# A change to a kernel

A Trainium2 kernel in raw Bass. Each change is traced through the code before it is run; then its result is given, and at the end why.

## The inputs

The reference program's inputs, by name, type and shape:

~~~text
x: float32 [2, 512, 1024]
ctx_4096: float32 [2, 1024, 1024]
L0_attn_attn_qkvw: float32 [1024, 3072]
L0_attn_attn_qkvb: float32 [3072]
L0_attn_attn_ow: float32 [1024, 1024]
L0_attn_attn_ob: float32 [1024]
L0_xattn_x1_scale: float32 [1]
L0_xattn_x1_zp: float32 [1]
L0_xattn_x2_scale: float32 [1]
L0_xattn_x2_zp: float32 [1]
L0_ffn_W_base: float32 [1024, 1024]
L0_ffn_b_base: float32 [1024]
L0_ffn_W_router: float32 [8, 1024]
L0_ffn_A: float32 [8, 16, 1024]
L0_ffn_B: float32 [8, 1024, 16]
~~~

## The kernel

This version passes the check below. Parts that the changes do not touch are left out, as marked.

~~~python
import concourse.bass as bass
from concourse import mybir
from concourse.alu_op_type import AluOpType as ALU
from contextlib import ExitStack
def decoder_layer(nc, xT, x, wqkv, qkvb, ow, ob, ctx_in, scales, wbT, bb, art, bt, out):
    f32, f32r, bf16, u32 = mybir.dt.float32, mybir.dt.float32r, mybir.dt.bfloat16, mybir.dt.uint32
    ACT = mybir.ActivationFunctionType
    AX = mybir.AxisListType.X
    P = 128
    H = x.shape[1]
    TOK = x.shape[0]
    NB = ctx_in.shape[0]
    S = TOK // NB
    KT = H // P
    HD = 32
    HPG = P // HD
    G = H // P
    QT = S // P
    NS = HPG * QT
    UNITS = G * NB
    SM_SCALE = float(HD) ** -0.5
    NE = 8
    ER = art.shape[2] - NE
    R = ER // NE
    SCALING = 32.0 / R
    EPS = 1e-5
    QMAX = 255.0
    MAGIC = 1.5 * 2.0 ** 23
    PACK_HI2, PACK_LO, SHIFT = HD, 2 * HD, 3 * HD
    NT = TOK // P
    PACK_INC = 6 * 16
    es = ExitStack()
    with es:
        KB = 1024
        base = 16512
        def at(name, off, shape, dt):
            return nc.alloc_sbuf_tensor_at(name, shape, dt, offset=base + int(off * KB))
        big_hi = at("big_hi", 0, [P, KT, H], f32r)
        big_lo = at("big_lo", 32, [P, KT, H], f32r)
        big_raw = at("big_raw", 32, [P, KT, H], f32)
        w_hi = at("w_hi", 64, [P, 3, KT, P], f32r)
        w_lo = at("w_lo", 76, [P, 3, KT, P], f32r)
        w_raw = at("w_raw", 88, [P, 3, KT, P], f32)
# ... lines 44 to 48 left out
        kp = at("kp", 124, [P, 2, HPG, S], f32r)
# ... lines 50 to 59 left out
        bias = at("bias", 191.875, [P, G, 3], f32)
# ... lines 61 to 64 left out
        sc = at("sc", 206.0625, [P, 12], f32)
# ... lines 66 to 98 left out
        banks = [es.enter_context(nc.psum_tensor(f"bank{i}", [P, 512], f32)) for i in range(8)]
        PROJ0, PROJ1, MAX0, ST0, CTX, LSUM = 0, 1, 2, 4, 6, 7
        ctx_d = nc.dram_tensor("ctx_scratch", [H, TOK], f32).ap()
        c2_d = nc.dram_tensor("c2_scratch", [NB * KT, P, H], bf16).ap()
        x2_d = nc.dram_tensor("x2_scratch", [TOK, H], f32).ap()
        ctx_v = ctx_d.rearrange("(k p) t -> p k t", p=P)
        ctx_tiles = ctx_in.rearrange("b (k p) n -> (b k) p n", p=P)
        names = """x_hi_ok x_lo_ok const_in w_in w_hi_ok w_split proj_done hi_ok lo_ok vT_ok vt_mm v_ok
        max_mm rowmax m_mm m_hi_ok m_ok shift_in st_mm exp_ok pool_sum psum_ok pv_mm l_mm recip_ok ctx_ok
        ctx_out const_ok idb_ok ctxq_in ctxq_1 ctxq_2 ctxq_ok c2_out ow_hi ow_lo wb_in const_w
        cs_mm corr_ok sc_ok
        cx_hi_ok cx_lo_ok cx7_in cx7_hi cx7_lo xr_ok a_half a_mm r1_half r1_ok st1 mv1 ve1 rstd1 nm1 x1_ok qp1 qp2 c1_ok tr_mm c1T_ok
        rs_mm b_mm k1 kc_ok x1c_ok t_ok r2_ok st2 mv2 ve2 rstd2 nm2 x2_ok
        bt_in bt_hi_ok bt_ok art_in wb_hi wb_lo_even wb_lo_odd xt_mm xt_ok xthi_ok xtlo_ok h_mm rv1 rv2 rv3 re_ok
        rw1 rw2 rw3 rw4 rw5 comb_ok hw_ok hwt_mm hwthi_ok hwtlo_ok c_mm xb_ok r3_ok st3 mv3 ve3 rstd3 nm3
        o_ok passed minus_ok""".split()
        sem = {n: es.enter_context(nc.semaphore(n)) for n in names}
        big_in = [[es.enter_context(nc.semaphore(f"big_in{b}_{k}")) for k in range(KT)] for b in range(NB)]
        c2_in = [es.enter_context(nc.semaphore(f"c2_in{b}")) for b in range(NB)]
        w_first = [es.enter_context(nc.semaphore(f"w_first{n}")) for n in range(3)]
        by_parity = {n: [es.enter_context(nc.semaphore(f"{n}_{q}")) for q in range(2)]
                     for n in ("a_in", "xr_in", "x2_in", "x2_out", "o_out")}
        packed = [es.enter_context(nc.semaphore(f"packed{j}")) for j in range(HPG)]
        block = es.enter_context(nc.Block())
        def steps_of(eng, step):
            step(0, 0, 0)
# ... lines 125 to 132 left out
        def stages(s):
            if not isinstance(s, int):
                return True, True, True
            return s < UNITS, 1 <= s <= UNITS, s >= 2
        def divides(s):
            return not isinstance(s, int) or s >= 3
        def wait_alone(eng, semaphore, value):
            eng.wait_ge(semaphore, value)
            eng.sem_inc(sem["passed"], 1)
        def bank(i, lo=0, hi=512):
            return banks[i][:, lo:hi]
        @block.sync
        def _(sp):
            wq_v = wqkv.rearrange("g p a k c -> g p (a k c)")
            sp.dma_start(w_raw[:, 0], wqkv[0, :, 0]).then_inc(w_first[0], 16)
            for b in range(NB):
                for k in range(KT):
                    sp.dma_start(big_raw[:, k, b * S:(b + 1) * S], xT[k * P:(k + 1) * P, b * S:(b + 1) * S]).then_inc(big_in[b][k], 16)
                    if b == 0 and k == 1:
                        sp.dma_start(bias[:, :, :], qkvb).then_inc(sem["const_in"], 16)
                        for n in range(4):
                            sp.dma_start(sc[:, n:n + 1], scales[n].rearrange("(a n) -> a n", a=1).to_broadcast([P, 1])).then_inc(sem["const_in"], 16)
                for n in (1, 2) if b == 0 else ():
                    sp.dma_start(w_raw[:, n], wqkv[0, :, n]).then_inc(w_first[n], 16)
            sp.dma_start(ob_sb[:, :], ob.rearrange("(a n) -> a n", a=1).to_broadcast([P, H])).then_inc(sem["const_w"], 16)
            def pack(s, par, j, which):
                rows = slice(j * HD, (j + 1) * HD)
                if which == "q":
                    parts = ((qp, 0, q_hi), (qp, PACK_HI2, q_lo), (qp, PACK_LO, q_hi))
                else:
                    parts = ((kp, 0, k_hi), (kp, PACK_HI2, k_hi), (kp, PACK_LO, k_lo))
                if not isinstance(s, int) or s >= 2:
                    sp.wait_ge(sem["st_mm"], NS * (s - 2) + QT * (j + 1))
                for dst, row, src in parts:
                    sp.dma_start(dst[row:row + HD, par, j, :].bitcast(f32), src[rows, :].bitcast(f32)).then_inc(packed[j], 16)
            def load_ow(h, projected):
                sp.wait_ge(sem["proj_done"], projected)
                for k in range(KT):
                    sp.dma_start(big_raw[:, k, h * S:(h + 1) * S], ow[k * P:(k + 1) * P, h * S:(h + 1) * S]).then_inc(big_in[h][k], 16)
            def load_c2(b):
                sp.wait_ge(sem["c2_out"], 16 * KT * (b + 1))
                sp.dma_start(c2[:, b], c2_d[b * KT:(b + 1) * KT].rearrange("k p n -> p k n")).then_inc(c2_in[b], 16)
            def store_context(u, q, gu):
                wait_alone(sp, sem["ctx_ok"], u + 1)
                sp.dma_start(ctx_d[bass.ds(gu * P, P), q * S:(q + 1) * S], ctxs[:, :]).then_inc(sem["ctx_out"], 16)
            def step(s, par, g):
                proj, maxima, finish = stages(s)
                if proj:
                    if not isinstance(s, int) or s >= 1:
                        wait_alone(sp, sem["ctxq_ok"], s)
                    sp.dma_start(c_raw[:, :], ctx_tiles[bass.ds(s, 1)].rearrange("a p n -> (a p) n")).then_inc(sem["ctxq_in"], 16)
                if proj and par == 0 and (not isinstance(s, int) or s < UNITS - 2):
                    wait_alone(sp, sem["w_split"], 3 * (g + 1))
                    sp.dma_start(w_raw[:].rearrange("p a k c -> p (a k c)"), wq_v[bass.ds(g + 1, 1)].rearrange("a p n -> (a p) n")).then_inc(sem["w_in"], 16)
                if divides(s) and (not isinstance(s, int) or s <= UNITS):
                    store_context(s - 3, 1 - par, g - 2 + par)
                if isinstance(s, int) and s == UNITS - 1:
                    load_ow(0, 3 * s)
                if proj:
                    sp.wait_ge(sem["lo_ok"], 2 * s + 1)
                    pack(s, par, 0, "q")
                    pack(s, par, 1, "q")
                    sp.wait_ge(sem["lo_ok"], 2 * s + 2)
                    pack(s, par, 0, "k")
                    pack(s, par, 1, "k")
                    pack(s, par, 2, "q")
                if maxima:
                    sp.wait_ge(sem["m_ok"], s)
                    for half in range(2):
                        sp.dma_start(qp[SHIFT + half:SHIFT + half + 1, 1 - par, :, :].rearrange("a j (t q) -> a (j t) q", q=P).bitcast(f32),
                                     m_row[:, half, :].bitcast(f32)).then_inc(sem["shift_in"], 16)
                if isinstance(s, int) and s == UNITS - 1:
                    sp.wait_ge(sem["proj_done"], 3 * UNITS)
                    load_c2(0)
                if proj:
                    pack(s, par, 2, "k")
                    pack(s, par, 3, "q")
                    pack(s, par, 3, "k")
                if proj:
                    wait_alone(sp, sem["ctxq_ok"], s + 1)
                    sp.dma_start(c2_d[bass.ds(s, 1)].rearrange("a p n -> (a p) n"), c_q[:, :]).then_inc(sem["c2_out"], 16)
            step(0, 0, 0)
            step(1, 1, 0)
# ... lines 216 to 233 left out
            def store_x2(m, par, i):
                wait_alone(sp, sem["x2_ok"], m + 1)
                sp.dma_start(x2_d[bass.ds(par * S + i * P, P), :], qtmp[:, par, :]).then_inc(by_parity["x2_out"][par], 16)
            def load_first_tile(q):
                sp.dma_start(cx_raw[:, q, 0:KT - 1], ctx_v[:, 0:KT - 1, q * S:q * S + P]).then_inc(by_parity["a_in"][q], 16)
            def load_last_group(q):
                sp.wait_ge(sem["ctx_ok"], UNITS - 1 + q)
                sp.dma_start(cx_raw[:, q, KT - 1, :], ctxs[:, 0:P]).then_inc(sem["cx7_in"], 16)
# ... lines 242 to 256 left out
            def load_wb(k):
                sp.dma_start(wb_raw[:, bass.ds(k, 1), :].rearrange("p a n -> p (a n)"), wbT[bass.ds(k * P, P), :]).then_inc(sem["wb_in"], 16)
# ... lines 259 to 291 left out
            def store(n, par, i):
                wait_alone(sp, sem["o_ok"], n + 1)
                sp.dma_start(out[bass.ds(par * S + i * P, P), :], r3[:, par, :]).then_inc(by_parity["o_out"][par], 16)
# ... lines 295 to 313 left out
        def _(pe):
# ... lines 315 to 319 left out
            def row_sums(u):
                pe.wait_ge(sem["psum_ok"], HPG * (u + 1))
                if not isinstance(u, int) or u + 2 <= UNITS:
                    pe.wait_ge(sem["m_ok"], u + 2)
                else:
                    pe.wait_ge(sem["recip_ok"], u)
                for j in range(HPG):
                    mm = nc.tensor.matmul(banks[LSUM][j * HD:(j + 1) * HD, :], ones[:, :], psumk[:, j, :],
                                          start=True, stop=True, skip_group_check=True)
                mm.then_inc(sem["l_mm"], 1)
            def step(s, par, g):
# ... lines 331 to 333 left out
                def transpose_v():
                    pe.wait_ge(sem["vT_ok"], s)
                    pe.wait_ge(sem["lo_ok"], 2 * s)
                    if isinstance(s, int) and s == 1:
                        pe.wait_ge(sem["const_ok"], 1)
                    for t in range(QT):
                        mm = nc.tensor.transpose(bank(PROJ0, t * P, (t + 1) * P), vT[:, t * P:(t + 1) * P], ident[:, :])
                    mm.then_inc(sem["vt_mm"], 1)
                def project(n):
                    piece, k = n // KT, n % KT
                    dst = bank(PROJ1 if piece != 1 else PROJ0)
                    if k == 0:
                        pe.wait_ge(sem["w_split"], 3 * g + piece + 1)
                        if piece == 0 and not first:
                            pe.wait_ge(sem["vT_ok"], s)
                        if piece == 1 and not first:
                            pe.wait_ge(sem["v_ok"], s)
                        if piece == 2:
                            pe.wait_ge(sem["lo_ok"], 2 * s + 1)
                    if isinstance(s, int) and s < NB and piece == 0:
                        pe.wait_ge(sem["x_lo_ok"], s * KT + k + 1)
                    mm = split_mm(dst, (w_hi[:, piece, k, :], w_lo[:, piece, k, :]),
                                  (big_hi[:, k, cols], big_lo[:, k, cols]), k, KT - 1)
                    if k == KT - 1:
                        mm.then_inc(sem["proj_done"], 1)
                def score(n):
                    j, t = n // QT, n % QT
                    if t == 0:
                        pe.wait_ge(packed[j], PACK_INC * s)
                    if n >= 2:
                        pe.wait_ge(sem["rowmax"], NS * (s - 1) + n - 1)
                    nc.tensor.matmul(bank(MAX0 + n % 2), qp[0:SHIFT, 1 - par, j, t * P:(t + 1) * P],
                                     kp[0:SHIFT, 1 - par, j, :], start=True, stop=True).then_inc(sem["max_mm"], 1)
                def maxima_to_rows():
                    pe.wait_ge(sem["rowmax"], NS * s)
                    if not isinstance(s, int) or s >= 3:
                        pe.wait_ge(sem["recip_ok"], s - 2)
                    nc.tensor.transpose(banks[LSUM][0:NS, 0:P], m_col[:, :], ident[:, :]).then_inc(sem["m_mm"], 1)
                def score_t(n):
                    j, t = n // QT, n % QT
                    if n == 0:
                        pe.wait_ge(sem["shift_in"], 32 * (s - 1))
                        if isinstance(s, int) and s == 2:
                            pe.wait_ge(sem["minus_ok"], 1)
                    if n >= 2:
                        pe.wait_ge(sem["exp_ok"], NS * (s - 2) + n - 1)
                    nc.tensor.matmul(bank(ST0 + n % 2), kp[0:SHIFT + 2, par, j, t * P:(t + 1) * P],
                                     qp[0:SHIFT + 2, par, j, :], start=True, stop=True).then_inc(sem["st_mm"], 1)
                def context():
                    pe.wait_ge(sem["v_ok"], s - 1)
                    if divides(s):
                        pe.wait_ge(sem["ctx_ok"], s - 2)
                    for t in range(QT):
                        pe.wait_ge(sem["exp_ok"], NS * (s - 1) - QT + t + 1)
                        for j in range(HPG):
                            mm = nc.tensor.matmul(banks[CTX][j * HD:(j + 1) * HD, :], v_nat[:, par, t, j * HD:(j + 1) * HD],
                                                  probs[:, j, t, :], start=(t == 0), stop=(t == QT - 1), skip_group_check=True)
                    mm.then_inc(sem["pv_mm"], 1)
                def last_steps():
                    for n in range(NS):
                        if maxima:
                            score(n)
                            if n == 1:
                                row_sums(s - 3)
                        score_t(n)
                        if maxima and n == 4:
                            pe.wait_ge(sem["v_ok"], UNITS)
                            pe.wait_ge(c2_in[0], 16)
                        if maxima and n >= 4:
                            for m in range((n - 4) * 4 // 3, (n - 3) * 4 // 3):
                                column_sums(0, m)
                        if not maxima:
                            if n == 0:
                                pe.wait_ge(c2_in[1], 16)
                            column_sums(1, n)
                    if maxima:
                        maxima_to_rows()
                    context()
                    if maxima:
                        row_sums(s - 2)
                if maxima:
                    transpose_v()
                if not proj:
                    last_steps()
                    return
                done = 0
# ... lines 420 to 439 left out
            FIRST_SCORE = 11
# ... lines 441 to 543 left out
            def last_step(n, par, i, more):
                hidden(n)
                base(n, par, 0)
                if more:
                    transpose_x2(n + 1, 1 - par, i + par)
                transpose_hw(n)
                if isinstance(n, int) and n == 0:
                    transpose_c1(NT - 1)
                base(n, par, 1)
                experts(n, par)
                if isinstance(n, int) and n == 0:
                    context_product(NT - 1, 1)
# ... lines 556 to 559 left out
                last_step(2 * i, 0, i, True)
                last_step(2 * i + 1, 1, i, True)
            last_step(NT - 2, 0, NT // 2 - 1, True)
            last_step(NT - 1, 1, NT // 2 - 1, False)
        @block.scalar
        def _(act):
            def split_x(b):
                cols = slice(b * S, (b + 1) * S)
                for k in range(KT):
                    act.wait_ge(big_in[b][k], 16)
                    nc.scalar.activation(big_hi[:, k, cols], big_raw[:, k, cols], ACT.Identity).then_inc(sem["x_hi_ok"], 1)
            split_x(0)
            act.wait_ge(sem["const_in"], 16 * 5)
            def round_ow(h, k):
                cols = slice(h * S, (h + 1) * S)
                act.wait_ge(big_in[h][k], 32)
                nc.scalar.activation(big_hi[:, k, cols], big_raw[:, k, cols], ACT.Identity).then_inc(sem["ow_hi"], 1)
            def step(s, par, g):
                proj, maxima, finish = stages(s)
                prev = not isinstance(s, int) or s >= 1
                for i in range(NS):
                    j, t = i // QT, i % QT
                    if finish:
                        act.wait_ge(sem["st_mm"], NS * (s - 2) + i + 1)
                        if t == 0 and (not isinstance(s, int) or s >= 3):
                            if j == 0:
                                act.wait_ge(sem["pv_mm"], s - 2)
                            act.wait_ge(sem["psum_ok"], HPG * (s - 3) + j + 1)
                        nc.scalar.activation(probs[:, j, t, :], bank(ST0 + i % 2), ACT.Exp, scale=SM_SCALE).then_inc(sem["exp_ok"], 1)
                    if proj and i in (4, 10):
                        piece = 0 if i == 4 else 1
                        wait_alone(act, sem["proj_done"], 3 * s + piece + 1)
                        if prev:
                            for h in range(HPG):
                                wait_alone(act, packed[h], PACK_INC * s)
                        nc.scalar.activation((q_hi, k_hi)[piece][:, :], bank(PROJ1 if piece == 0 else PROJ0), ACT.Identity,
                                             bias=bias[:, bass.ds(g, 1), piece:piece + 1].rearrange("p a b -> p (a b)")).then_inc(sem["hi_ok"], 1)
                    if isinstance(s, int) and s == UNITS - 1 and i % 2:
                        round_ow(0, i // 2)
                    if isinstance(s, int) and s == UNITS + 1 and i == 8:
                        split_last_group(0)
                if isinstance(s, int) and s == 0:
                    split_x(1)
                if proj:
                    act.wait_ge(sem["proj_done"], 3 * s + 3)
                    if prev:
                        wait_alone(act, sem["vt_mm"], s)
                    nc.scalar.activation(vT[:, :], bank(PROJ1), ACT.Identity,
                                         bias=bias[:, bass.ds(g, 1), 2:3].rearrange("p a b -> p (a b)")).then_inc(sem["vT_ok"], 1)
            step(0, 0, 0)
            step(1, 1, 0)
# ... lines 611 to 613 left out
                step(2 * g, 0, g)
                step(2 * g + 1, 1, g)
            step(UNITS - 2, 0, G - 1)
            step(UNITS - 1, 1, G - 1)
            step(UNITS, 0, G)
            def split_first_tile(q):
                act.wait_ge(by_parity["a_in"][q], 16)
                nc.scalar.activation(cx_hi[q][:, 0:KT - 1].rearrange("p k c -> p (k c)"),
                                     cx_raw[:, q, 0:KT - 1].rearrange("p k c -> p (k c)"), ACT.Identity).then_inc(sem["cx_hi_ok"], 1)
            def split_last_group(q):
                act.wait_ge(sem["cx7_in"], 16 * (q + 1))
                nc.scalar.activation(cx_hi[q][:, KT - 1, :], cx_raw[:, q, KT - 1, :], ACT.Identity).then_inc(sem["cx7_hi"], 1)
            act.wait_ge(sem["st_mm"], NS * (UNITS - 1))
            split_first_tile(0)
            step(UNITS + 1, 1, G)
            def split_cx(n, par, i):
                act.wait_ge(by_parity["a_in"][par], 16 * (i + 1))
                if not isinstance(n, int) or n >= 2:
                    act.wait_ge(sem["a_mm"], n - 1)
                nc.scalar.activation(cx_hi[par][:].rearrange("p k c -> p (k c)"), cx_raw[:, par].rearrange("p k c -> p (k c)"), ACT.Identity).then_inc(sem["cx_hi_ok"], 1)
            def copy_c1T(m, q):
                act.wait_ge(sem["tr_mm"], m + 1)
                nc.scalar.activation(c1T[:, q].rearrange("p k c -> p (k c)"), banks[4][:, :].bitcast(bf16), ACT.Copy).then_inc(sem["c1T_ok"], 1)
# ... lines 637 to 643 left out
            def normalise(row, dst, r, wait, done, n):
                act.wait_ge(sem[wait], n + 1)
                nc.scalar.activation(dst, r, ACT.Identity, scale=mv[:, row, 2:3], bias=mv[:, row, 3:4]).then_inc(sem[done], 1)
            def round_wb(h, k):
                cols = slice(h * 512, (h + 1) * 512)
                nc.scalar.activation(big_hi[:, k, cols], wb_raw[:, k, cols], ACT.Identity).then_inc(sem["wb_hi"], 1)
# ... lines 650 to 657 left out
            def exp_logits(n):
                act.wait_ge(sem["rv3"], n + 1)
                nc.scalar.activation(rt[:, 8:16], rt[:, 0:8], ACT.Exp, bias=rt[:, 16:17]).then_inc(sem["re_ok"], 1)
            def tail_step(n, par, i):
# ... lines 662 to 683 left out
                if not isinstance(n, int) or n >= 2:
                    act.wait_ge(by_parity["x2_out"][par], 16 * i)
                nc.scalar.activation(qtmp[:, par, :], x1s[:, par, :], ACT.Identity, scale=sc[:, 4:5], bias=sc[:, 1:2]).then_inc(sem["qp1"], 1)
                if last:
                    for k in range(2, KT):
                        round_wb(1, k)
                if last:
                    exp_logits(0)
                if prev:
                    normalise(1, qtmp[:, 1 - par, :], x1s[:, 1 - par, :], "nm2", "x2_ok", n - 1)
            act.wait_ge(sem["st_mm"], NS * UNITS)
            for k in range(KT):
                round_ow(1, k)
            split_first_tile(1)
            tail_step(0, 0, 0)
            tail_step(1, 1, 0)
            with act.Fori(1, NT // 2 - 1) as i:
# ... lines 701 to 704 left out
            def last_step(n, par, more):
                if not isinstance(n, int) or n >= 2:
                    exp_logits(n)
                if more:
                    copy_x2T(n + 1, 1 - par)
                if isinstance(n, int) and n == 0:
                    copy_c1T(NT - 1, 1)
                    scale_product(NT - 1, 1)
                    exp_logits(1)
                    normalise(1, qtmp[:, 1, :], x1s[:, 1, :], "nm2", "x2_ok", NT - 1)
                act.wait_ge(sem["nm3"], n + 1)
                nc.scalar.activation(r3[:, par, :], r3[:, par, :], ACT.Identity, scale=mv[:, 0, 2:3], bias=mv[:, 0, 3:4]).then_inc(sem["o_ok"], 1)
            last_step(0, 0, True)
            last_step(1, 1, True)
# ... lines 719 to 721 left out
            last_step(NT - 2, 0, True)
            last_step(NT - 1, 1, False)
        @block.gpsimd
        def _(pool):
            def split_w(g_next, piece, done):
                if done is None:
                    pool.wait_ge(w_first[piece], 16)
                else:
                    pool.wait_ge(sem["w_in"], 16 * g_next)
                if done is not None:
                    wait_alone(pool, sem["proj_done"], done)
                nc.gpsimd.tensor_scalar(w_hi[:, piece], w_raw[:, piece], 1.0, 0.0, ALU.mult, ALU.add).then_inc(sem["w_hi_ok"], 1)
                pool.wait_ge(sem["w_hi_ok"], 3 * g_next + piece + 1)
                nc.gpsimd.tensor_tensor(w_lo[:, piece], w_raw[:, piece], w_hi[:, piece].bitcast(f32), ALU.subtract).then_inc(sem["w_split"], 1)
            split_w(0, 0, None)
            nc.gpsimd.memset(ident[:, :], 0.0).then_inc(sem["idb_ok"], 1)
            nc.gpsimd.memset(ones[:, :], 1.0).then_inc(sem["idb_ok"], 1)
            nc.gpsimd.memset(onesb[:, :], 1.0).then_inc(sem["idb_ok"], 1)
            nc.gpsimd.memset(consts[:, 0:1], -0.5).then_inc(sem["idb_ok"], 1)
            nc.gpsimd.iota(iota[:, :], [[1, NE]], channel_multiplier=0, allow_small_or_imprecise_dtypes=True).then_inc(sem["idb_ok"], 1)
            pool.wait_ge(sem["idb_ok"], 5)
            nc.gpsimd.affine_select(out=ident[:, :], in_=ident[:, :], compare_op=ALU.not_equal, fill=1.0,
                                    base=0, pattern=[[-1, P]], channel_multiplier=1).then_inc(sem["idb_ok"], 1)
            pool.wait_ge(sem["idb_ok"], 6)
            nc.gpsimd.tensor_copy(identb[:, :], ident[:, :]).then_inc(sem["const_ok"], 1)
            split_w(0, 1, None)
            split_w(0, 2, None)
            def add_keys(s, j):
                u = s - 2
                pool.wait_ge(sem["exp_ok"], NS * u + QT * (j + 1))
                if j == 0 and (not isinstance(s, int) or s >= 3):
                    pool.wait_ge(sem["l_mm"], s - 2)
                nc.gpsimd.tensor_tensor(psumk[:, j, :], probs[:, j, 0, :], probs[:, j, 1, :], ALU.add).then_inc(sem["pool_sum"], 1)
                pool.wait_ge(sem["pool_sum"], 2 * HPG * u + 2 * j + 1)
                nc.gpsimd.tensor_tensor(psumk[:, j, :], psumk[:, j, :], probs[:, j, 2, :], ALU.add).then_inc(sem["pool_sum"], 1)
                pool.wait_ge(sem["pool_sum"], 2 * HPG * u + 2 * j + 2)
                nc.gpsimd.tensor_tensor(psumk[:, j, :], psumk[:, j, :], probs[:, j, 3, :], ALU.add).then_inc(sem["psum_ok"], 1)
            def step(s, par, g):
                proj, maxima, finish = stages(s)
                split = proj and par == 1 and (not isinstance(s, int) or s < UNITS - 1)
                if proj:
                    wait_alone(pool, sem["ctxq_in"], 16 * (s + 1))
                    if isinstance(s, int) and s == 0:
                        pool.wait_ge(sem["sc_ok"], 3)
                    nc.gpsimd.tensor_scalar(c_raw[:, :], c_raw[:, :], sc[:, 6:7], sc[:, 3:4], ALU.mult, ALU.add).then_inc(sem["ctxq_1"], 1)
                if finish:
                    add_keys(s, 0)
                if split:
                    split_w(g + 1, 0, 3 * s + 1)
                if finish:
                    add_keys(s, 1)
                    add_keys(s, 2)
                    add_keys(s, 3)
                if split:
                    split_w(g + 1, 1, 3 * s + 2)
                    split_w(g + 1, 2, 3 * s + 3)
            steps_of(pool, step)
            def residual(par, i):
                pool.wait_ge(by_parity["xr_in"][par], 16 * (i + 1))
                nc.gpsimd.tensor_tensor(xres[:, par, :], xres[:, par, :], ob_sb[:, :], ALU.add).then_inc(sem["xr_ok"], 1)
            def rstd(ve, ok, n, row):
                pool.wait_ge(sem[ve], n)
                nc.gpsimd.tensor_tensor(mv[:, row, 2:3], mv[:, row, 1:2], consts[:, 0:1], ALU.pow).then_inc(sem[ok], 1)
# ... lines 785 to 823 left out
            def last_step(n, par, i):
                pool.wait_ge(by_parity["x2_in"][par], 16 * (i + 1))
                if not isinstance(n, int) or n >= 2:
                    pool.wait_ge(sem["r3_ok"], n - 1)
                nc.gpsimd.tensor_tensor(xb[:, par, :], x2s[:, par, :], bb_sb[:, :], ALU.add).then_inc(sem["xb_ok"], 1)
                if isinstance(n, int) and n == 0:
                    tail_step(NT, 0, NT // 2)
                rstd("ve3", "rstd3", n + 1, 0)
            pool.wait_ge(sem["bt_in"], 32)
            last_step(0, 0, 0)
            last_step(1, 1, 0)
            with pool.Fori(1, NT // 2) as i:
                last_step(2 * i, 0, i)
                last_step(2 * i + 1, 1, i)
        @block.vector
        def _(dve):
            nc.vector.memset(kp[SHIFT:SHIFT + 2, :, :, :].bitcast(f32), -1.0).then_inc(sem["minus_ok"], 1)
            dve.wait_ge(sem["const_in"], 16 * 5)
            nc.vector.reciprocal(sc[:, 4:5], sc[:, 0:1])
            nc.vector.reciprocal(sc[:, 6:7], sc[:, 2:3])
            nc.vector.tensor_scalar(sc[:, 5:6], sc[:, 0:1], sc[:, 2:3], None, ALU.mult)
            nc.vector.tensor_scalar(sc[:, 7:8], sc[:, 1:2], 0.0, QMAX, ALU.max, ALU.min)
            nc.vector.tensor_scalar(sc[:, 8:9], sc[:, 3:4], 0.0, QMAX, ALU.max, ALU.min).then_inc(sem["sc_ok"], 1)
            dve.wait_ge(sem["sc_ok"], 1)
            nc.vector.tensor_scalar(sc[:, 7:9], sc[:, 7:9], MAGIC, -MAGIC, ALU.add, ALU.add).then_inc(sem["sc_ok"], 1)
            dve.wait_ge(sem["sc_ok"], 2)
            nc.vector.tensor_tensor(sc[:, 9:10], sc[:, 7:8], sc[:, 1:2], ALU.subtract)
            nc.vector.tensor_tensor(sc[:, 10:11], sc[:, 8:9], sc[:, 3:4], ALU.subtract).then_inc(sem["sc_ok"], 1)
            dve.wait_ge(sem["sc_ok"], 3)
            for n in range(2):
                last = nc.vector.tensor_scalar(consts[:, 1 + n:2 + n], sc[:, 7 + n:8 + n], MAGIC, None, ALU.add)
            last.then_inc(sem["sc_ok"], 1)
            dve.wait_ge(sem["sc_ok"], 4)
            def split_x(b):
                cols = slice(b * S, (b + 1) * S)
                for k in range(KT):
                    dve.wait_ge(sem["x_hi_ok"], b * KT + k + 1)
                    nc.vector.tensor_tensor(big_lo[:, k, cols], big_raw[:, k, cols], big_hi[:, k, cols].bitcast(f32), ALU.subtract).then_inc(sem["x_lo_ok"], 1)
            split_x(0)
            def split_ow(h, k):
                cols = slice(h * S, (h + 1) * S)
                dve.wait_ge(sem["ow_hi"], h * KT + k + 1)
                nc.vector.tensor_tensor(big_lo[:, k, cols], big_raw[:, k, cols], big_hi[:, k, cols].bitcast(f32), ALU.subtract).then_inc(sem["ow_lo"], 1)
            def divide(u):
                dve.wait_ge(sem["l_mm"], u + 1)
                nc.vector.reciprocal(recip[:, :], bank(LSUM)).then_inc(sem["recip_ok"], 1)
                dve.wait_ge(sem["recip_ok"], u + 1)
                if not isinstance(u, int) or u >= 1:
                    dve.wait_ge(sem["ctx_out"], 16 * u)
                nc.vector.tensor_tensor(ctxs[:, :], bank(CTX), recip[:, :], ALU.mult).then_inc(sem["ctx_ok"], 1)
            def step(s, par, g):
                proj, maxima, finish = stages(s)
                def low(piece):
                    dve.wait_ge(sem["hi_ok"], 2 * s + piece + 1)
                    hi, lo = ((q_hi, q_lo), (k_hi, k_lo))[piece]
                    nc.vector.scalar_tensor_tensor(lo[:, :], bank(PROJ1 if piece == 0 else PROJ0),
                                                   bias[:, bass.ds(g, 1), piece:piece + 1].rearrange("p a b -> p (a b)"),
                                                   hi[:, :].bitcast(f32), ALU.add, ALU.subtract).then_inc(sem["lo_ok"], 1)
                def clip_context():
                    dve.wait_ge(sem["ctxq_1"], s + 1)
                    if not isinstance(s, int) or s >= 1:
                        dve.wait_ge(sem["c2_out"], 16 * s)
                    nc.vector.tensor_scalar(c_raw[:, :], c_raw[:, :], 0.0, QMAX, ALU.max, ALU.min).then_inc(sem["ctxq_2"], 1)
                def round_context():
                    dve.wait_ge(sem["ctxq_2"], s + 1)
                    nc.vector.tensor_scalar(c_q[:, :], c_raw[:, :], MAGIC, consts[:, 2:3], ALU.add, ALU.subtract).then_inc(sem["ctxq_ok"], 1)
                if maxima:
                    dve.wait_ge(sem["vt_mm"], s)
                    if not isinstance(s, int) or s >= 3:
                        dve.wait_ge(sem["pv_mm"], s - 2)
                    nc.vector.tensor_copy(v_nat[:, 1 - par].rearrange("p t c -> p (t c)"), bank(PROJ0)).then_inc(sem["v_ok"], 1)
                if divides(s) and proj:
                    divide(s - 3)
                for n in range(NS):
                    if not proj and n == 2:
                        divide(s - 3)
                    if maxima:
                        dve.wait_ge(sem["max_mm"], NS * (s - 1) + n + 1)
                        if n == 0 and (not isinstance(s, int) or s >= 2):
                            dve.wait_ge(sem["m_mm"], s - 1)
                        nc.vector.reduce_max(m_col[:, n:n + 1], bank(MAX0 + n % 2), AX).then_inc(sem["rowmax"], 1)
                    if proj and n in (3, 10):
                        low(0 if n == 3 else 1)
                    if proj and n == 8:
                        clip_context()
                    if isinstance(s, int) and s == UNITS - 1 and n % 2:
                        split_ow(0, n // 2)
                    if proj and n == 12:
                        round_context()
                if isinstance(s, int) and s == 0:
                    split_x(1)
                if maxima:
                    dve.wait_ge(sem["m_mm"], s)
                    if not isinstance(s, int) or s >= 2:
                        dve.wait_ge(sem["shift_in"], 32 * (s - 1))
                    nc.vector.tensor_copy(m_row[:, 0, :], banks[LSUM][0:NS, 0:P]).then_inc(sem["m_hi_ok"], 1)
                    dve.wait_ge(sem["m_hi_ok"], s)
                    nc.vector.tensor_tensor(m_row[:, 1, :], banks[LSUM][0:NS, 0:P], m_row[:, 0, :].bitcast(f32), ALU.subtract).then_inc(sem["m_ok"], 1)
            step(0, 0, 0)
            step(1, 1, 0)
# ... lines 924 to 931 left out
            def column_correction(b):
                dve.wait_ge(sem["cs_mm"], b + 1)
                for h in range(2):
                    last = nc.vector.tensor_scalar(corr[:, b, h * 512:(h + 1) * 512], bank(2 * b + h), sc[:, 9:10], sc[:, 5:6], ALU.mult, ALU.mult)
                last.then_inc(sem["corr_ok"], 1)
            def split_first_tile(q):
                dve.wait_ge(sem["cx_hi_ok"], q + 1)
                nc.vector.tensor_tensor(cx_lo[q][:, 0:KT - 1], cx_raw[:, q, 0:KT - 1], cx_hi[q][:, 0:KT - 1].bitcast(f32), ALU.subtract).then_inc(sem["cx_lo_ok"], 1)
            def split_last_group(q):
                dve.wait_ge(sem["cx7_hi"], q + 1)
                nc.vector.tensor_tensor(cx_lo[q][:, KT - 1, :], cx_raw[:, q, KT - 1, :], cx_hi[q][:, KT - 1, :].bitcast(f32), ALU.subtract).then_inc(sem["cx7_lo"], 1)
            divide(UNITS - 2)
            column_correction(0)
            split_first_tile(0)
            split_last_group(0)
            column_correction(1)
            for k in range(KT):
                split_ow(1, k)
            split_first_tile(1)
            divide(UNITS - 1)
            def split_cx(n, par):
                dve.wait_ge(sem["cx_hi_ok"], n + 1)
                nc.vector.tensor_tensor(cx_lo[par][:, :], cx_raw[:, par], cx_hi[par][:, :].bitcast(f32), ALU.subtract).then_inc(sem["cx_lo_ok"], 1)
            def stats(r, row, n, a, b, c):
                for h in range(2):
# ... lines 957 to 962 left out
            def minus_mean(row, n, ok, done):
                dve.wait_ge(sem[ok], n)
                nc.vector.tensor_scalar(mv[:, row, 3:4], mv[:, row, 0:1], mv[:, row, 2:3], -1.0, ALU.mult, ALU.mult).then_inc(sem[done], 1)
# ... lines 966 to 1077 left out
            def last_step(n, par, i, more):
                if not isinstance(n, int) or n >= 2:
                    route(n)
                split_hw(n)
                if more:
                    split_x2T(n + 1, 1 - par)
                if isinstance(n, int) and n == 0:
                    row_correction(NT - 1)
                    add_product(NT - 1, 1)
                    route(1)
                    product_stats(NT - 1, 1)
                    minus_mean(1, NT, "rstd2", "nm2")
                dve.wait_ge(sem["c_mm"], n + 1)
                dve.wait_ge(sem["xb_ok"], n + 1)
                if not isinstance(n, int) or n >= 2:
                    dve.wait_ge(by_parity["o_out"][par], 16 * i)
                for h in range(2):
                    cols = slice(h * 512, (h + 1) * 512)
                    last = nc.vector.tensor_tensor(r3[:, par, cols], bank(2 * par + h), xb[:, par, cols], ALU.add)
                last.then_inc(sem["r3_ok"], 1)
                dve.wait_ge(sem["r3_ok"], n + 1)
                if not isinstance(n, int) or n >= 1:
                    dve.wait_ge(sem["o_ok"], n)
                stats(r3[:, par, :], 0, n + 1, "st3", "mv3", "ve3")
                minus_mean(0, n + 1, "rstd3", "nm3")
# ... lines 1103 to 1113 left out
def kernel(x, ctx_4096, L0_attn_attn_qkvw, L0_attn_attn_qkvb, L0_attn_attn_ow, L0_attn_attn_ob,
# ... lines 1115 to 1119 left out
    P = 128
    B, S, H = x.shape
    G = H // P
# ... lines 1123 to 1136 left out
    E, R, _ = L0_ffn_A.shape
# ... lines 1138 to 1141 left out
    aps = [nc.dram_tensor(f"in_{n}", a.shape, mybir.dt.from_np(a.dtype), kind="ExternalInput").ap() for n, a in arrays.items()]
    out = nc.dram_tensor("out", (B * S, H), mybir.dt.float32, kind="ExternalOutput").ap()
# ... lines 1144 to 1147 left out
~~~

## The check

Each version is built for the chip and then run in the instruction-level simulator with its race detector on. The run must end, and the outputs must be finite and agree with the reference within bounds. A version can fail by a data race, a semaphore race, a deadlock, NaN or inf, wrong values, a read of memory that it has not written, or a refusal by the build. The simulator fills memory that was never written with NaN and refuses most reads of bytes that still belong to an earlier tile.

## Change 1, to the kernel above

~~~diff
--- before.py
+++ after.py
@@ -103,7 +103,7 @@
         x2_d = nc.dram_tensor("x2_scratch", [TOK, H], f32).ap()
         ctx_v = ctx_d.rearrange("(k p) t -> p k t", p=P)
         ctx_tiles = ctx_in.rearrange("b (k p) n -> (b k) p n", p=P)
-        names = """x_hi_ok x_lo_ok const_in w_in w_hi_ok w_split proj_done hi_ok lo_ok vT_ok vt_mm v_ok
+        names = """x_hi_ok x_lo_ok wq_hi wq_lo const_in w_in w_hi_ok w_split proj_done hi_ok lo_ok vT_ok vt_mm v_ok
         max_mm rowmax m_mm m_hi_ok m_ok shift_in st_mm exp_ok pool_sum psum_ok pv_mm l_mm recip_ok ctx_ok
         ctx_out const_ok idb_ok ctxq_in ctxq_1 ctxq_2 ctxq_ok c2_out ow_hi ow_lo wb_in const_w
         cs_mm corr_ok sc_ok
@@ -115,7 +115,8 @@
         sem = {n: es.enter_context(nc.semaphore(n)) for n in names}
         big_in = [[es.enter_context(nc.semaphore(f"big_in{b}_{k}")) for k in range(KT)] for b in range(NB)]
         c2_in = [es.enter_context(nc.semaphore(f"c2_in{b}")) for b in range(NB)]
-        w_first = [es.enter_context(nc.semaphore(f"w_first{n}")) for n in range(3)]
+        wq_in = [es.enter_context(nc.semaphore(f"wq_in{half}")) for half in range(2)]
+        w_first = [es.enter_context(nc.semaphore(f"w_first{n}")) for n in (1, 2)]
         by_parity = {n: [es.enter_context(nc.semaphore(f"{n}_{q}")) for q in range(2)]
                      for n in ("a_in", "xr_in", "x2_in", "x2_out", "o_out")}
         packed = [es.enter_context(nc.semaphore(f"packed{j}")) for j in range(HPG)]
@@ -143,17 +144,23 @@
             return banks[i][:, lo:hi]
         @block.sync
         def _(sp):
+            def load_x(b, k):
+                sp.dma_start(big_raw[:, k, b * S:(b + 1) * S], xT[k * P:(k + 1) * P, b * S:(b + 1) * S]).then_inc(big_in[b][k], 16)
             wq_v = wqkv.rearrange("g p a k c -> g p (a k c)")
-            sp.dma_start(w_raw[:, 0], wqkv[0, :, 0]).then_inc(w_first[0], 16)
-            for b in range(NB):
-                for k in range(KT):
-                    sp.dma_start(big_raw[:, k, b * S:(b + 1) * S], xT[k * P:(k + 1) * P, b * S:(b + 1) * S]).then_inc(big_in[b][k], 16)
-                    if b == 0 and k == 1:
-                        sp.dma_start(bias[:, :, :], qkvb).then_inc(sem["const_in"], 16)
-                        for n in range(4):
-                            sp.dma_start(sc[:, n:n + 1], scales[n].rearrange("(a n) -> a n", a=1).to_broadcast([P, 1])).then_inc(sem["const_in"], 16)
-                for n in (1, 2) if b == 0 else ():
-                    sp.dma_start(w_raw[:, n], wqkv[0, :, n]).then_inc(w_first[n], 16)
+            for half in range(2):
+                ks = slice(half * KT // 2, (half + 1) * KT // 2)
+                sp.dma_start(w_raw[:, 0, ks], wqkv[0, :, 0, ks]).then_inc(wq_in[half], 16)
+                if half == 0:
+                    load_x(0, 0)
+            for k in range(1, KT):
+                load_x(0, k)
+            sp.dma_start(bias[:, :, :], qkvb).then_inc(sem["const_in"], 16)
+            for n in (1, 2):
+                sp.dma_start(w_raw[:, n], wqkv[0, :, n]).then_inc(w_first[n - 1], 16)
+            for n in range(4):
+                sp.dma_start(sc[:, n:n + 1], scales[n].rearrange("(a n) -> a n", a=1).to_broadcast([P, 1])).then_inc(sem["const_in"], 16)
+            for k in range(KT):
+                load_x(1, k)
             sp.dma_start(ob_sb[:, :], ob.rearrange("(a n) -> a n", a=1).to_broadcast([P, H])).then_inc(sem["const_w"], 16)
             def pack(s, par, j, which):
                 rows = slice(j * HD, (j + 1) * HD)
@@ -182,20 +189,22 @@
                         wait_alone(sp, sem["ctxq_ok"], s)
                     sp.dma_start(c_raw[:, :], ctx_tiles[bass.ds(s, 1)].rearrange("a p n -> (a p) n")).then_inc(sem["ctxq_in"], 16)
                 if proj and par == 0 and (not isinstance(s, int) or s < UNITS - 2):
-                    wait_alone(sp, sem["w_split"], 3 * (g + 1))
+                    wait_alone(sp, sem["w_split"], 3 * (g + 1) - 1)
                     sp.dma_start(w_raw[:].rearrange("p a k c -> p (a k c)"), wq_v[bass.ds(g + 1, 1)].rearrange("a p n -> (a p) n")).then_inc(sem["w_in"], 16)
+                if isinstance(s, int) and s == UNITS - 1:
+                    load_ow(0, 3 * s)
                 if divides(s) and (not isinstance(s, int) or s <= UNITS):
                     store_context(s - 3, 1 - par, g - 2 + par)
-                if isinstance(s, int) and s == UNITS - 1:
-                    load_ow(0, 3 * s)
                 if proj:
                     sp.wait_ge(sem["lo_ok"], 2 * s + 1)
-                    pack(s, par, 0, "q")
-                    pack(s, par, 1, "q")
+                    early = range(HPG if isinstance(s, int) and s < 2 else 2)
+                    for j in early:
+                        pack(s, par, j, "q")
                     sp.wait_ge(sem["lo_ok"], 2 * s + 2)
                     pack(s, par, 0, "k")
                     pack(s, par, 1, "k")
-                    pack(s, par, 2, "q")
+                    if 2 not in early:
+                        pack(s, par, 2, "q")
                 if maxima:
                     sp.wait_ge(sem["m_ok"], s)
                     for half in range(2):
@@ -206,7 +215,8 @@
                     load_c2(0)
                 if proj:
                     pack(s, par, 2, "k")
-                    pack(s, par, 3, "q")
+                    if 3 not in early:
+                        pack(s, par, 3, "q")
                     pack(s, par, 3, "k")
                 if proj:
                     wait_alone(sp, sem["ctxq_ok"], s + 1)
@@ -342,8 +352,10 @@
                 def project(n):
                     piece, k = n // KT, n % KT
                     dst = bank(PROJ1 if piece != 1 else PROJ0)
-                    if k == 0:
-                        pe.wait_ge(sem["w_split"], 3 * g + piece + 1)
+                    if first and piece == 0 and k in (0, KT // 2):
+                        pe.wait_ge(sem["wq_lo"], 1 + 2 * k // KT)
+                    elif k == 0:
+                        pe.wait_ge(sem["w_split"], 3 * g + piece)
                         if piece == 0 and not first:
                             pe.wait_ge(sem["vT_ok"], s)
                         if piece == 1 and not first:
@@ -396,6 +408,8 @@
                             if n == 1:
                                 row_sums(s - 3)
                         score_t(n)
+                        if not maxima and n == 1:
+                            row_sums(s - 3)
                         if maxima and n == 4:
                             pe.wait_ge(sem["v_ok"], UNITS)
                             pe.wait_ge(c2_in[0], 16)
@@ -409,8 +423,6 @@
                     if maxima:
                         maxima_to_rows()
                     context()
-                    if maxima:
-                        row_sums(s - 2)
                 if maxima:
                     transpose_v()
                 if not proj:
@@ -594,9 +606,11 @@
                                 wait_alone(act, packed[h], PACK_INC * s)
                         nc.scalar.activation((q_hi, k_hi)[piece][:, :], bank(PROJ1 if piece == 0 else PROJ0), ACT.Identity,
                                              bias=bias[:, bass.ds(g, 1), piece:piece + 1].rearrange("p a b -> p (a b)")).then_inc(sem["hi_ok"], 1)
-                    if isinstance(s, int) and s == UNITS - 1 and i % 2:
-                        round_ow(0, i // 2)
-                    if isinstance(s, int) and s == UNITS + 1 and i == 8:
+                    if isinstance(s, int) and s == UNITS - 1 and i >= NS - KT:
+                        round_ow(0, i - (NS - KT))
+                    if isinstance(s, int) and s == UNITS + 1 and i == 6:
+                        split_first_tile(0)
+                    if isinstance(s, int) and s == UNITS + 1 and i == 12:
                         split_last_group(0)
                 if isinstance(s, int) and s == 0:
                     split_x(1)
@@ -617,14 +631,13 @@
             step(UNITS - 1, 1, G - 1)
             step(UNITS, 0, G)
             def split_first_tile(q):
+                act.wait_ge(sem["st_mm"], NS * (UNITS - 1 + q))
                 act.wait_ge(by_parity["a_in"][q], 16)
                 nc.scalar.activation(cx_hi[q][:, 0:KT - 1].rearrange("p k c -> p (k c)"),
                                      cx_raw[:, q, 0:KT - 1].rearrange("p k c -> p (k c)"), ACT.Identity).then_inc(sem["cx_hi_ok"], 1)
             def split_last_group(q):
                 act.wait_ge(sem["cx7_in"], 16 * (q + 1))
                 nc.scalar.activation(cx_hi[q][:, KT - 1, :], cx_raw[:, q, KT - 1, :], ACT.Identity).then_inc(sem["cx7_hi"], 1)
-            act.wait_ge(sem["st_mm"], NS * (UNITS - 1))
-            split_first_tile(0)
             step(UNITS + 1, 1, G)
             def split_cx(n, par, i):
                 act.wait_ge(by_parity["a_in"][par], 16 * (i + 1))
@@ -691,7 +704,6 @@
                     exp_logits(0)
                 if prev:
                     normalise(1, qtmp[:, 1 - par, :], x1s[:, 1 - par, :], "nm2", "x2_ok", n - 1)
-            act.wait_ge(sem["st_mm"], NS * UNITS)
             for k in range(KT):
                 round_ow(1, k)
             split_first_tile(1)
@@ -725,15 +737,18 @@
         def _(pool):
             def split_w(g_next, piece, done):
                 if done is None:
-                    pool.wait_ge(w_first[piece], 16)
+                    pool.wait_ge(w_first[piece - 1], 16)
                 else:
                     pool.wait_ge(sem["w_in"], 16 * g_next)
                 if done is not None:
                     wait_alone(pool, sem["proj_done"], done)
                 nc.gpsimd.tensor_scalar(w_hi[:, piece], w_raw[:, piece], 1.0, 0.0, ALU.mult, ALU.add).then_inc(sem["w_hi_ok"], 1)
-                pool.wait_ge(sem["w_hi_ok"], 3 * g_next + piece + 1)
+                pool.wait_ge(sem["w_hi_ok"], 3 * g_next + piece)
                 nc.gpsimd.tensor_tensor(w_lo[:, piece], w_raw[:, piece], w_hi[:, piece].bitcast(f32), ALU.subtract).then_inc(sem["w_split"], 1)
-            split_w(0, 0, None)
+            for half in range(2):
+                ks = slice(half * KT // 2, (half + 1) * KT // 2)
+                pool.wait_ge(wq_in[half], 16)
+                nc.gpsimd.tensor_scalar(w_hi[:, 0, ks], w_raw[:, 0, ks], 1.0, 0.0, ALU.mult, ALU.add).then_inc(sem["wq_hi"], 1)
             nc.gpsimd.memset(ident[:, :], 0.0).then_inc(sem["idb_ok"], 1)
             nc.gpsimd.memset(ones[:, :], 1.0).then_inc(sem["idb_ok"], 1)
             nc.gpsimd.memset(onesb[:, :], 1.0).then_inc(sem["idb_ok"], 1)
@@ -837,6 +852,18 @@
                 last_step(2 * i + 1, 1, i)
         @block.vector
         def _(dve):
+            def split_wq(half):
+                ks = slice(half * KT // 2, (half + 1) * KT // 2)
+                dve.wait_ge(sem["wq_hi"], half + 1)
+                nc.vector.tensor_tensor(w_lo[:, 0, ks], w_raw[:, 0, ks], w_hi[:, 0, ks].bitcast(f32), ALU.subtract).then_inc(sem["wq_lo"], 1)
+            def split_x(b):
+                cols = slice(b * S, (b + 1) * S)
+                for k in range(KT):
+                    if b == 0 and k in (0, 2):
+                        split_wq(k // 2)
+                    dve.wait_ge(sem["x_hi_ok"], b * KT + k + 1)
+                    nc.vector.tensor_tensor(big_lo[:, k, cols], big_raw[:, k, cols], big_hi[:, k, cols].bitcast(f32), ALU.subtract).then_inc(sem["x_lo_ok"], 1)
+            split_x(0)
             nc.vector.memset(kp[SHIFT:SHIFT + 2, :, :, :].bitcast(f32), -1.0).then_inc(sem["minus_ok"], 1)
             dve.wait_ge(sem["const_in"], 16 * 5)
             nc.vector.reciprocal(sc[:, 4:5], sc[:, 0:1])
@@ -854,12 +881,6 @@
                 last = nc.vector.tensor_scalar(consts[:, 1 + n:2 + n], sc[:, 7 + n:8 + n], MAGIC, None, ALU.add)
             last.then_inc(sem["sc_ok"], 1)
             dve.wait_ge(sem["sc_ok"], 4)
-            def split_x(b):
-                cols = slice(b * S, (b + 1) * S)
-                for k in range(KT):
-                    dve.wait_ge(sem["x_hi_ok"], b * KT + k + 1)
-                    nc.vector.tensor_tensor(big_lo[:, k, cols], big_raw[:, k, cols], big_hi[:, k, cols].bitcast(f32), ALU.subtract).then_inc(sem["x_lo_ok"], 1)
-            split_x(0)
             def split_ow(h, k):
                 cols = slice(h * S, (h + 1) * S)
                 dve.wait_ge(sem["ow_hi"], h * KT + k + 1)
@@ -906,8 +927,6 @@
                         low(0 if n == 3 else 1)
                     if proj and n == 8:
                         clip_context()
-                    if isinstance(s, int) and s == UNITS - 1 and n % 2:
-                        split_ow(0, n // 2)
                     if proj and n == 12:
                         round_context()
                 if isinstance(s, int) and s == 0:
@@ -940,6 +959,8 @@
             def split_last_group(q):
                 dve.wait_ge(sem["cx7_hi"], q + 1)
                 nc.vector.tensor_tensor(cx_lo[q][:, KT - 1, :], cx_raw[:, q, KT - 1, :], cx_hi[q][:, KT - 1, :].bitcast(f32), ALU.subtract).then_inc(sem["cx7_lo"], 1)
+            for k in range(KT):
+                split_ow(0, k)
             divide(UNITS - 2)
             column_correction(0)
             split_first_tile(0)
~~~

### Trace

1. The diff, in order.
- Names: adds `wq_hi`, `wq_lo`, `wq_in[2]`; `w_first` shrinks to two entries for pieces 1 and 2.
- Sync start: `w_raw[:, 0]` arrives in two halves; the x, bias, scale and weight loads are reordered.
- Sync step: the wait before the next `w_raw` load becomes `3 * (g + 1) - 1`; `load_ow(0)` goes ahead of `store_context`; q packs 2 and 3 go earlier for s < 2.
- PE `project`: waits on `wq_lo` for the first piece 0, otherwise on `w_split` at `3 * g + piece`.
- PE `last_steps`: `row_sums(14)` moves from the end of step 16 into step 17 at n == 1.
- ACT: `round_ow(0)` moves to i = 8..15, `split_first_tile(0)` into step 17; a `st_mm` wait moves into the helper.
- Pool: the first piece-0 split writes only `w_hi`; counts drop by one.
- Vector: `split_wq` writes `w_lo[:, 0]`; `split_x(0)` precedes the memset and scale work; `split_ow(0)` moves after the steps.

2. Shapes. `bank(2 * b + h)` with 512 columns and `h` in 0..1 gives H = 1024, so KT = 8 and G = 8. With NB = 2 and S = 512, QT = 4, NS = 16, UNITS = 16. Halves are k 0..3 and 4..7. The new operands of `split_wq` are in SBUF on matching partitions, f32 with an f32r output as in the old Pool subtraction; the Vector engine may read and write SBUF.

3. Counts of `w_split`. Pool increments it for pieces 1 and 2 of group 0 (values 1, 2), then for group 1 (3, 4, 5), and finally group 7 ends at 23. PE waits `3 * g + piece`: g = 0 piece 1 gives 1, g = 1 piece 0 gives 3, g = 7 piece 2 gives 23. Pool's own wait on `w_hi_ok` uses the same numbers. At s = 1 piece 0 the wait is on 0, but PE already waited for `wq_lo` 1 and 2 in step 0. The counts agree.

4. Does PE see both halves of piece 0? `pe.wait_ge(sem["wq_lo"], 1 + 2 * k // KT)` gives 1 at k = 0 and 2 at k = 4. `split_wq(1)` runs before Vector's k = 2 subtraction and waits for `wq_hi` 2, which Pool raises after `wq_in[1]`. The Pool write of `w_hi` is covered through `wq_lo`. No cycle appears: ACT's `split_x(0)` needs only `big_in`.

5. Who still reads `w_raw[:, 0]` when it is overwritten? Before, both readers were Pool instructions, and the last one incremented `w_split`. Now the subtraction is `nc.vector.tensor_tensor(w_lo[:, 0, ks], w_raw[:, 0, ks], ...)` and increments `wq_lo` only. Sync at s = 0, g = 0 runs `wait_alone(sp, sem["w_split"], 3 * (g + 1) - 1)`, that is `w_split` >= 2, then starts the DMA over all of `w_raw[:]`.

6. Can `w_split` = 2 imply `wq_lo` = 2 indirectly? Pool's path to that value waits for `wq_in[0]`, `wq_in[1]`, `idb_ok` 5 and 6, `w_first[0]`, `w_first[1]` and `w_hi_ok` 1 and 2. All are DMA increments or Pool's own. The wait for `sc_ok` 3, which would follow Vector's `split_x(0)`, is in Pool's `step(0)`, after both splits. Sync itself has no wait before this one: at s = 0 the `ctxq_ok` wait is skipped. The starting loads have none.

7. Vector's side: `split_wq(1)` comes after `x_hi_ok` 1 and 2 and two subtractions of x. Neither Sync nor Pool waits for any of that. The read of `w_raw[:, 0, 4:8]`, and of `w_raw[:, 0, 0:4]` too, is therefore unordered with the group-1 DMA into the same bytes. The x loads being issued before the piece 1 and 2 loads make the read likely to be early, but the Trainium skill page on DMA (DMA: Bandwidth & Descriptors) says that completion is not FIFO per issuing engine and that the completion semaphore is the ordering a kernel has. Timing is not an edge. This is a write-after-read race, present in step 0.

8. Is the same hole open for later groups? For g_next >= 1 Pool does both instructions on piece 0, and `w_split` 5, 8, ... covers them. Only the first reload is exposed.

9. Early packs. For s = 0 and 1 all q parts follow `lo_ok` at 2s + 1, so `q_hi` and `q_lo` exist. The six DMAs per `packed[j]` still total 96, and ACT waits for `PACK_INC * s` before overwriting `q_hi`. The target rows 0..95 do not touch the memset rows 96, 97, which `minus_ok` guards. That move is ordered.

10. `row_sums(14)` in step 17. It waits for `psum_ok` 60 and `m_ok` 16, both produced in step 16, so the LSUM bank has been read by Vector. Step 16's `context()` precedes it on PE, so `divide(14)` still finds CTX complete at `l_mm` 15. Step 17's `context()` waits for `ctx_ok` 15, reachable since the row sums are issued at n == 1; Pool's `add_keys(17, 0)` waits for `l_mm` 15, also reachable. No cycle is found.

11. `ow` loads and splits. `load_ow(0, 45)` overwrites columns 0..511, while step 15 projects columns 512..1023 (batch 1). ACT at i = 8..15 calls k = 0..7, and Vector's later `split_ow(0, k)` waits for `ow_hi` k + 1. The removed `act.wait_ge(sem["st_mm"], NS * UNITS)` is already implied by ACT's step 17, i = 15, and reappears in `split_first_tile(1)`. `split_first_tile(0)` keeps its wait for 240. The bodies of `out_project` and `column_sums` are partly unseen, so nothing further is claimed there.

12. Weighing. The counts, packs and tail moves close on printed lines. The reload of `w_raw` at step 0 does not: moving the reader to Vector left `w_split` >= 2 as the only guard, with no chain from `wq_lo`. It is early and does not depend on unseen bodies. The forecast is that the race detector reports a data race between Vector's read of `w_raw[:, 0]` and Sync's DMA write.

Verdict before the run: it fails with a data race (chance of passing: 8 in 100).

### Result

The version failed with a data race.

~~~text
RaceCondition: Single-core race (core 0)
WRITE(w_raw_54) without proper synchronization with prior op READ(w_raw_54) which is DVE instruction #1, but this WRITE is only synchronized with DVE instructions through #0. The current op is SDMA packets on HWDGE queue of SP (qSPDynamicHW) engines 0,1,2,3,4,5,6,7,8,9,10,11,12,13,14,15 (#27 on engine 0).
Prior Instruction I-4813 : DVE TensorTensor wait:S[wq_hi]>=1 out=[dt.float32r@w_lo_53_set:[[3072, 128], [1, 512]]] in=[dt.float32@w_raw_54_set:[[3072, 128], [1, 512]], dt.float32@w_hi_52_set:[[3072, 128], [1, 512]]] op=AluOpType.subtract  update:S[wq_lo]++1
Current Instruction I-146 :  SP DMACopy out=[dt.float32@w_raw_54_set:[[3072, 128], [1, 3072]]] in=[dt.float32@in_wqkv_set+393216:[[3072, 128], [1, 3072]]] queue=qSPDynamicHW mode=Copy oob_is_err=True cce_op=AluOpType.bypass single_packet=False ant_dge_precooked=True  update:S[w_in]+=16
~~~

## Trying a fix

Steps 5 to 7 found this. DVE instruction #1 is `split_wq(0)`, waiting `wq_hi` >= 1; the unordered write is the first `w_in` DMA on SP's queue. `split_wq(1)` is equally exposed. The repair must supply `wq_lo` >= 2 to Sync at s = 0; later reloads remain covered by `w_split`.

~~~diff
--- before.py
+++ after.py
@@ -190,4 +190,6 @@
                     sp.dma_start(c_raw[:, :], ctx_tiles[bass.ds(s, 1)].rearrange("a p n -> (a p) n")).then_inc(sem["ctxq_in"], 16)
                 if proj and par == 0 and (not isinstance(s, int) or s < UNITS - 2):
+                    if isinstance(s, int) and s == 0:
+                        wait_alone(sp, sem["wq_lo"], 2)
                     wait_alone(sp, sem["w_split"], 3 * (g + 1) - 1)
                     sp.dma_start(w_raw[:].rearrange("p a k c -> p (a k c)"), wq_v[bass.ds(g + 1, 1)].rearrange("a p n -> (a p) n")).then_inc(sem["w_in"], 16)
~~~

Vector raises `wq_lo` to 2 only after both reads of `w_raw[:, 0]`, so the group-1 DMA becomes ordered behind them. No cycle arises: `split_wq` needs only starting loads, Pool's halves and ACT's first x tiles, all issued or run without this reload. The extra increments of `passed` meet no printed wait. The main risk is a second fault in the moved tail code, whose matmul bodies are partly left out; the printed lines there close. Chance of passing: 86 in 100.

The patched version passed the check.

The run confirms that making Sync wait for both `wq_lo` increments removes the race, and that the check finds no other fault, in the printed lines or in those left out; the patched version was not run on a chip. The patch adds one increment of `passed`, not several. The wait cures the fault and adds no more order than the two reads need. It gives up only the freedom to issue the first reload before Vector's two subtractions. No other printed reload needs it: later groups' piece 0 is split wholly by Pool.

## Why change 1 failed

A write into a buffer must be ordered after every read of its old bytes. Between engines only a semaphore gives that order: the Trainium skill (Trainium Architecture — The Big Picture) states that the engines run in parallel and synchronize only through semaphores. Before the change both readers were Pool instructions, so `w_split` >= 3 covered all three pieces. After it, `w_split` >= 2 covers Pool's reads alone and leaves out Vector's. A chip has the same missing order: if Vector lags, `w_lo` could be computed from group 1 weights; how often that would happen was not measured.

The trace in hindsight. The forecast was right, and steps 5 to 7 decided it. The pass of the patched version bears out step 8: the first reload was the only one exposed.



Step 11 calls the bodies of `out_project` and `column_sums` partly unseen; no line of either body is printed, and no printed line of the kernel names `out_project`. Step 12 therefore goes too far in saying that the tail moves close on printed lines: the matmuls that read the split `ow` are left out. The run passed with all the moves in place, though none was tested alone.

To carry over. When a reader of a buffer that is later overwritten moves to another engine, check that the overwriting instruction is still ordered after that read, for example by a wait ahead of it on its engine for the semaphore that the read raises, or for one whose counted increments follow the read.
